# A change to a kernel

A Trainium2 kernel in Tile. Each change is traced through the code before it is run; then its result is given, and at the end why.

## The inputs

From the reference program:

~~~python
kernel_name = 'mk_gps_d1_gnn_r8_bff6d9'
~~~

The reference program's inputs, by name, type and shape:

~~~text
x: float32 [384, 1024]
src: int32 [12288]
dst: int32 [12288]
edge_type_5: int32 [12288]
L0_gnn_edge_type_weights: float32 [4]
L0_gnn_wq: float32 [1024, 1024]
L0_gnn_bq: float32 [1024]
L0_gnn_wk: float32 [1024, 1024]
L0_gnn_bk: float32 [1024]
L0_gnn_wv: float32 [1024, 1024]
L0_gnn_bv: float32 [1024]
L0_gnn_wiq: float32 [1024, 1024]
L0_gnn_biq: float32 [1024]
L0_gnn_wik: float32 [1024, 1024]
L0_gnn_bik: float32 [1024]
L0_gnn_wiv: float32 [1024, 1024]
L0_gnn_biv: float32 [1024]
L0_gnn_wo: float32 [1024, 1024]
L0_gnn_bo: float32 [1024]
L0_mix_Wq: float32 [1024, 1024]
L0_mix_bq: float32 [1024]
L0_mix_Wk: float32 [1024, 1024]
L0_mix_bk: float32 [1024]
L0_mix_Wv: float32 [1024, 1024]
L0_mix_bv: float32 [1024]
L0_mix_Wo: float32 [1024, 1024]
L0_mix_bo: float32 [1024]
L0_ffn_base_W: float32 [1024, 1024]
L0_ffn_base_b: float32 [1024]
L0_ffn_disc_mu: float32 [8, 1024]
L0_ffn_disc_sigma: float32 [8, 1024]
L0_ffn_down_W: float32 [8, 1024, 64]
L0_ffn_down_b: float32 [8, 64]
L0_ffn_up_W: float32 [8, 64, 1024]
L0_ffn_up_b: float32 [8, 1024]
L0_ffn_conv_W: float32 [8, 1024, 1024]
L0_ffn_conv_b: float32 [8, 1024]
~~~

## The kernel

This version passes the check below.

~~~python
from contextlib import ExitStack
import numpy as np
import concourse.bass as bass
import concourse.tile as tile
from concourse import mybir
from concourse.masks import make_identity
F32 = mybir.dt.float32
F32R = mybir.dt.float32r
I32 = mybir.dt.int32
AF = mybir.ActivationFunctionType
ALU = mybir.AluOpType
AX = mybir.AxisListType
PSUM = bass.MemoryType.PSUM
DRAM = bass.MemoryType.DRAM
N = 384
D = 1024
E = 12288
NC = E // 128
H = 16
NE = 8
R = 64
KC = D // 128
TC = N // 128
WAVE = 4
EPS = 1e-5
NOEDGE = -8e30
MATS = ["mix_q", "mix_k", "mix_v", "mix_o", "wv", "wiv", "wq", "wk", "wiq", "wik", "wo", "base"]
BIAS_COLS = ["mix_bq", "mix_bk", "mix_bv", "bv", "bq", "bk", "biq", "bik", "biv"]
def bcast_rows(ap, offset, n, parts=128):
    return bass.AP(tensor=ap.tensor, offset=ap.offset + offset, ap=[[0, parts], [1, n]])
def gps_layer(tc, A, out):
    nc = tc.nc
    stack = ExitStack()
    pool = lambda name, bufs, **kw: stack.enter_context(tc.tile_pool(name=name, bufs=bufs, **kw))
    bc = lambda ap: ap.bitcast(F32)
    main = pool("main", 1)
    wp = pool("wp", 6)
    dram = pool("dram", 1, space=DRAM)
    psA = pool("psA", 2, space=PSUM)
    psS = pool("psS", 2, space=PSUM)
    psT = pool("psT", 2, space=PSUM)
    psO = pool("psO", 2, space=PSUM)
    def bank(p, name):
        return p.tile([128, 512], F32, tag="b", name=name)
    units = []
    for i in range(KC):
        units += [("mix_q", i), ("mix_k", i), ("mix_v", i)]
    units += [("mix_o", k) for k in range(KC)]
    for m in ["wv", "wiv", "wq", "wk"]:
        units += [(m, k) for k in range(KC)]
    for j in range(KC):
        units += [("wiq", j), ("wik", j)]
    units += [("wo", k) for k in range(KC)]
    pos = {u: i for i, u in enumerate(units)}
    ready = {}
    def split(hi, lo, src):
        nc.scalar.copy(hi, src)
        nc.vector.tensor_tensor(lo, src, bc(hi), op=ALU.subtract)
    def load_unit(src, key, pool_=wp, tags=("wh", "wl"), bufs=None):
        raw = wp.tile([128, D], F32, tag="raw", name="raw", bufs=2)
        nc.sync.dma_start(raw, src)
        wh = pool_.tile([128, D], F32R, tag=tags[0], name="wh", bufs=bufs)
        wl = pool_.tile([128, D], F32R, tag=tags[1], name="wl", bufs=bufs)
        split(wh, wl, raw)
        ready[key] = (wh, wl)
    nxt = [0]
    def prefetch(upto):
        while nxt[0] < len(units) and nxt[0] <= upto:
            m, k = units[nxt[0]]
            load_unit(A["W"][MATS.index(m) * KC + k], units[nxt[0]])
            nxt[0] += 1
    def unit(m, k, ahead=4):
        prefetch(pos[(m, k)] + ahead)
        return ready[(m, k)]
    nc.scalar.preload_act_table_set("natural_log_exp_and_others")
    x = main.tile([128, TC, D], F32, name="x")
    for t, e in enumerate([nc.sync, nc.scalar, nc.gpsimd]):
        e.dma_start(x[:, t], A["x"][t * 128:(t + 1) * 128])
    prefetch(1)
    bcol = main.tile([128, len(BIAS_COLS), KC], F32, name="bcol")
    nc.scalar.dma_start(bcol, A["bcol"].rearrange("p (b k) -> p b k", k=KC))
    bias = lambda name, k: bcol[:, BIAS_COLS.index(name), k:k + 1]
    ident = main.tile([128, 128], F32, name="ident")
    make_identity(nc, ident)
    ones_f = main.tile([128, 128], F32, name="ones_f")
    nc.vector.memset(ones_f, 1.0)
    hsum = main.tile([128, 128], F32R, name="hsum")
    nc.vector.tensor_copy(hsum, ones_f)
    for r in range(2):
        nc.vector.tensor_scalar(hsum[r * 64:r * 64 + 64, (1 - r) * 64:(2 - r) * 64],
                                ones_f[r * 64:r * 64 + 64, :64], 0.0, None, op0=ALU.mult)
    eps = main.tile([128, 1], F32, name="eps")
    nc.vector.memset(eps, EPS)
    mask = main.tile([128, TC, N], F32, name="mask")
    xnh = main.tile([128, KC, N], F32R, tag="xoh", name="xnh")
    xnl = main.tile([128, KC, N], F32R, tag="xol", name="xnl")
    def rstd_of(var, sp, tag):
        ln = sp.tile([128, 1], F32, tag="ln" + tag, name="ln")
        nc.scalar.activation(ln, var, AF.Ln, bias=eps, scale=1.0)
        y = sp.tile([128, 1], F32, tag="y" + tag, name="y")
        nc.scalar.activation(y, ln, AF.Exp, scale=-0.5)
        ve = sp.tile([128, 1], F32, tag="ve" + tag, name="ve")
        nc.vector.tensor_scalar(ve, var, EPS, -0.5, op0=ALU.add, op1=ALU.mult)
        z = sp.tile([128, 1], F32, tag="z" + tag, name="z")
        nc.vector.scalar_tensor_tensor(z, y, ve, y, op0=ALU.mult, op1=ALU.mult)
        r = sp.tile([128, 1], F32, tag="r" + tag, name="r")
        nc.vector.scalar_tensor_tensor(r, z, 1.5, y, op0=ALU.add, op1=ALU.mult)
        return r
    def layernorm(src, dst, sp, tag=""):
        st = sp.tile([128, 2, 6], F32, tag="st" + tag, name="st")
        for c in range(2):
            nc.vector.bn_stats(st[:, c], src[:, c * 512:(c + 1) * 512])
        mv = sp.tile([128, 2], F32, tag="mv" + tag, name="mv")
        nc.vector.bn_aggr(mv, st)
        r = rstd_of(mv[:, 1:2], sp, tag)
        nc.vector.tensor_scalar(dst, src, mv[:, 0:1], r, op0=ALU.subtract, op1=ALU.mult)
    def transpose_tile(src, t, hi, lo, each=None):
        for g in range(2):
            pt = bank(psT, "ptx")
            for q in range(4):
                nc.tensor.transpose(pt[:, q * 128:(q + 1) * 128], src[:, (g * 4 + q) * 128:(g * 4 + q + 1) * 128], ident)
            p3 = pt.rearrange("p (q n) -> p q n", q=4)
            hd = hi[:, g * 4:g * 4 + 4, t * 128:(t + 1) * 128]
            nc.scalar.copy(hd, p3)
            nc.vector.tensor_tensor(lo[:, g * 4:g * 4 + 4, t * 128:(t + 1) * 128], p3, bc(hd), op=ALU.subtract)
            if each is not None:
                each(g, t, p3)
    def s_steps(ps, m, i, xh, xl, wide=N):
        wh, wl = unit(m, i)
        wh = wh.rearrange("p (k o) -> p k o", k=KC)
        wl = wl.rearrange("p (k o) -> p k o", k=KC)
        for k in range(KC):
            nc.tensor.matmul(ps[:, :N], lhsT=wh[:, k], rhs=xh[:, k], start=(k == 0), stop=False)
            nc.tensor.matmul(ps[:, :N], lhsT=wh[:, k], rhs=xl[:, k], start=False, stop=False)
            nc.tensor.matmul(ps[:, :N], lhsT=wl[:, k], rhs=xh[:, k], start=False, stop=(k == KC - 1))
            yield
    def drain(gen):
        for _ in gen:
            pass
    def m_step(ps, w, xh, xl, k, t, start, stop):
        wh, wl = w
        ts = slice(t * 128, (t + 1) * 128)
        for hf in range(2):
            hs = slice(hf * 512, (hf + 1) * 512)
            nc.tensor.matmul(ps[hf], lhsT=xh[:, k, ts], rhs=wh[:, hs], start=start, stop=False)
            nc.tensor.matmul(ps[hf], lhsT=xh[:, k, ts], rhs=wl[:, hs], start=False, stop=False)
        for hf in range(2):
            hs = slice(hf * 512, (hf + 1) * 512)
            nc.tensor.matmul(ps[hf], lhsT=xl[:, k, ts], rhs=wh[:, hs], start=False, stop=stop)
    def m_banks():
        return [[bank(p, "pm") for _ in range(2)] for p in (psA, psS, psO)]
    def m_type(m, xh, xl, done, tail=3):
        ps = m_banks()
        for k in range(KC - tail):
            w = unit(m, k)
            for t in range(TC):
                m_step(ps[t], w, xh, xl, k, t, k == 0, False)
            if k % 2 == 0:
                mask_go(1)
        ws = [unit(m, k, ahead=3) for k in range(KC - tail, KC)]
        for t in range(TC):
            for k in range(KC - tail, KC):
                m_step(ps[t], ws[k - KC + tail], xh, xl, k, t, k == 0, k == KC - 1)
            done(t, ps[t])
    def evac_s(ps, name, k, hi, lo):
        nc.scalar.activation(hi, ps[:, :N], AF.Identity, bias=bias(name, k), scale=1.0)
        nc.vector.scalar_tensor_tensor(lo, ps[:, :N], bias(name, k), bc(hi), op0=ALU.add, op1=ALU.subtract)
    table = dram.tile([N * N, 1], F32, name="table")
    mstack = ExitStack()
    mp = mstack.enter_context(tc.tile_pool(name="mp", bufs=2, side="right"))
    def mask_steps():
        ewb = mp.tile([128, 4], F32, name="ewb", bufs=1)
        nc.gpsimd.dma_start(ewb, bcast_rows(A["ew"], 0, 4))
        eT = mp.tile([128, 3, NC], I32, name="eT", bufs=1)
        nc.gpsimd.dma_start(eT, A["eT"].rearrange("p (a c) -> p a c", a=3))
        sp = mp.tile([128, 4, 4], F32, name="sp", bufs=1)
        nc.vector.tensor_scalar(sp[:, 0], ewb, -1.0, None, op0=ALU.mult)
        nc.vector.tensor_tensor(sp[:, 0], sp[:, 0], ewb, op=ALU.min)
        nc.scalar.activation(sp[:, 1], sp[:, 0], AF.Exp)
        nc.scalar.activation(sp[:, 2], sp[:, 1], AF.Ln, bias=1.0, scale=1.0)
        nc.vector.scalar_tensor_tensor(sp[:, 3], ewb, 0.0, sp[:, 2], op0=ALU.max, op1=ALU.add)
        w8 = mp.tile([128, 4], F32, name="w8", bufs=1)
        nc.vector.tensor_scalar(w8, sp[:, 3], 8.0, None, op0=ALU.mult)
        key = mp.tile([128, NC], F32, name="key", bufs=1)
        nc.vector.scalar_tensor_tensor(key, eT[:, 0], float(N), eT[:, 1], op0=ALU.mult, op1=ALU.add)
        typ = mp.tile([128, NC], F32, name="typ", bufs=1)
        nc.vector.tensor_copy(typ, eT[:, 2])
        val = mp.tile([128, NC], F32, name="val", bufs=1)
        tmp = mp.tile([128, NC], F32, name="tmp", bufs=1)
        nc.vector.tensor_scalar(val, typ, 0.0, w8[:, 3:4], op0=ALU.is_le, op1=ALU.mult)
        for t in range(4):
            nc.vector.tensor_scalar(tmp, typ, float(t + 1), w8[:, t:t + 1],
                                    op0=ALU.is_equal if t < 3 else ALU.is_ge, op1=ALU.mult)
            nc.vector.tensor_add(val, val, tmp)
        yield
        init = mp.tile([128, TC * N], F32, name="init", bufs=1)
        nc.gpsimd.memset(init, NOEDGE)
        w3 = mp.tile([128, 1], F32, name="w3", bufs=1)
        nc.vector.tensor_copy(w3, w8[:, 3:4])
        nc.gpsimd.dma_start(table.rearrange("(p m) o -> p (m o)", p=128), init)
        for t in range(TC):
            diag = bass.AP(tensor=table.tensor, offset=table.offset + t * 128 * (N + 1), ap=[[N + 1, 128], [1, 1]])
            nc.gpsimd.dma_start(diag, w3)
        up = mp.tile([128, WAVE * 128], F32, name="up", bufs=1)
        nc.gpsimd.memset(up, 1.0)
        nc.gpsimd.affine_select(up[:, :128], up[:, :128], pattern=[[1, 128]], base=0, channel_multiplier=-1,
                                compare_op=ALU.is_gt, fill=0.0)
        yield
        dep = mybir.DependencyInfo(mybir.DependencyClass.Sync, mybir.DependencyReason.DATA)
        dup = mp.tile([128, NC], F32, name="dup", bufs=1)
        idx = mp.tile([128, NC], I32, name="idx", bufs=1)
        prev = []
        for wv in range(NC // WAVE):
            gs = slice(wv * WAVE, (wv + 1) * WAVE)
            rs = mp.tile([128, 2, WAVE * 128], I32, name="rs")
            for i, n in enumerate(["src", "dst"]):
                nc.sync.dma_start(rs[:, i], bcast_rows(A[n], wv * WAVE * 128, WAVE * 128))
            rk = mp.tile([128, WAVE * 128], F32, name="rk", bufs=1)
            nc.vector.scalar_tensor_tensor(rk, rs[:, 0], float(N), rs[:, 1], op0=ALU.mult, op1=ALU.add)
            junk = mp.tile([128, WAVE * 128], F32, name="junk", bufs=1)
            for c in range(WAVE):
                L = (WAVE - c) * 128
                g = wv * WAVE + c
                nc.vector.scalar_tensor_tensor(junk[:, :L], rk[:, c * 128:], key[:, g:g + 1], up[:, :L],
                                               op0=ALU.is_equal, op1=ALU.mult, accum_out=dup[:, g:g + 1])
            nc.vector.scalar_tensor_tensor(idx[:, gs], dup[:, gs], float(N * N), key[:, gs], op0=ALU.mult, op1=ALU.add)
            cur = []
            for c in range(WAVE):
                g = wv * WAVE + c
                dma = nc.gpsimd.indirect_dma_start(
                    out=table, out_offset=bass.IndirectOffsetOnAxis(ap=idx[:, g:g + 1], axis=0),
                    in_=val[:, g:g + 1], in_offset=None, bounds_check=N * N - 1, oob_is_err=False)
                for o in cur:
                    tc.declare_no_dep(dma.ins, o.ins, reason="one wave writes each cell at most once")
                for o in prev:
                    tc.add_manual_dep(dma.ins, o.ins.name, dep, reason="a later edge wins")
                cur.append(dma)
            prev = cur
            yield
        rd = nc.gpsimd.dma_start(mask, table.rearrange("(t p m) o -> p t (m o)", p=128, t=TC))
        for o in prev:
            tc.add_manual_dep(rd.ins, o.ins.name, dep, reason="the last edges are in")
        yield
    masker = mask_steps()
    def mask_go(n=1):
        for _ in range(n):
            next(masker, None)
    with tc.tile_pool(name="early", bufs=2) as ep:
        xn = ep.tile([128, TC, D], F32, name="xn", bufs=1)
        for t in range(TC):
            layernorm(x[:, t], xn[:, t], ep)
        for t in range(TC):
            transpose_tile(xn[:, t], t, xnh, xnl)
        prefetch(4)
        brow = ep.tile([128, 2, D], F32, name="brow", bufs=1)
        for i in range(2):
            nc.gpsimd.dma_start(brow[:, i], bcast_rows(A["brow"], i * D, D))
        mask_go(2)
        for i in range(2):
            for t in range(TC):
                nc.gpsimd.tensor_tensor(x[:, t], x[:, t], brow[:, i], op=ALU.add)
        mh = main.tile([128, KC, N], F32R, tag="qh", name="mh")
        ml = main.tile([128, KC, N], F32R, tag="ql", name="ml")
        for i in range(KC):
            sq = []
            for m in "qk":
                ps = bank(psA, "ps")
                drain(s_steps(ps, "mix_" + m, i, xnh, xnl))
                s = ep.tile([128, N], F32, tag="sq" + m, name="sq")
                nc.scalar.activation(s, ps[:, :N], AF.Square, bias=bias("mix_b" + m, i), scale=1.0)
                sq.append(s)
            s2 = ep.tile([128, N], F32, name="s2")
            nc.vector.tensor_tensor(s2, sq[0], sq[1], op=ALU.add)
            ex = ep.tile([128, N], F32, name="ex")
            nc.scalar.activation(ex, s2, AF.Exp, scale=-0.5)
            eh = ep.tile([128, N], F32R, name="eh")
            nc.vector.tensor_copy(eh, ex)
            el = ep.tile([128, N], F32R, name="el")
            nc.vector.tensor_tensor(el, ex, bc(eh), op=ALU.subtract)
            pv = bank(psS, "pv")
            drain(s_steps(pv, "mix_v", i, xnh, xnl))
            pc = bank(psO, "pc")
            nc.tensor.matmul(pc[:, :N], lhsT=hsum, rhs=eh, start=True, stop=False)
            nc.tensor.matmul(pc[:, :N], lhsT=hsum, rhs=el, start=False, stop=True)
            vb = ep.tile([128, N], F32, name="vb")
            nc.scalar.activation(vb, pv[:, :N], AF.Identity, bias=bias("mix_bv", i), scale=1.0)
            cv = ep.tile([128, N], F32, name="cv")
            nc.vector.tensor_tensor(cv, vb, pc[:, :N], op=ALU.mult)
            split(mh[:, i], ml[:, i], cv)
            mask_go(1)
        def done_mix(t, ps):
            for hf in range(2):
                xs = x[:, t, hf * 512:(hf + 1) * 512]
                nc.vector.tensor_tensor(xs, ps[hf], xs, op=ALU.add)
        m_type("mix_o", mh, ml, done_mix)
    vstack = ExitStack()
    vk = vstack.enter_context(tc.tile_pool(name="vk", bufs=1))
    vh = vk.tile([128, KC, N], F32R, tag="vh", name="vh")
    vl = vk.tile([128, KC, N], F32R, tag="vl", name="vl")
    vst = vk.tile([128, TC, H, 128], F32R, name="vst")
    def proj(m, b, hi, lo):
        for i in range(KC):
            ps = bank(psA, "ps")
            drain(s_steps(ps, m, i, xnh, xnl))
            evac_s(ps, b, i, hi[:, i], lo[:, i])
            mask_go(1)
    proj("wv", "bv", vh, vl)
    def done_v(t, ps):
        for hf in range(2):
            p3 = ps[hf].rearrange("p (h d) -> p h d", d=64)
            hd = vst[:, t, hf * 8:(hf + 1) * 8, 0:64]
            nc.scalar.copy(hd, p3)
            nc.vector.tensor_tensor(vst[:, t, hf * 8:(hf + 1) * 8, 64:128], p3, bc(hd), op=ALU.subtract)
    m_type("wiv", vh, vl, done_v)
    qh = main.tile([128, KC, N], F32R, tag="qh", name="qh")
    ql = main.tile([128, KC, N], F32R, tag="ql", name="ql")
    proj("wq", "bq", qh, ql)
    kh = vk.tile([128, KC, N], F32R, tag="vh", name="kh")
    kl = vk.tile([128, KC, N], F32R, tag="vl", name="kl")
    proj("wk", "bk", kh, kl)
    mask_go(NC)
    mstack.close()
    oh = main.tile([128, KC, N], F32R, tag="xoh", name="oh")
    ol = main.tile([128, KC, N], F32R, tag="xol", name="ol")
    astack = ExitStack()
    ap = astack.enter_context(tc.tile_pool(name="ap", bufs=2, side="right"))
    def head_steps(h, q2, k2, ot):
        r = slice(64 * (h % 2), 64 * (h % 2) + 64)
        o = slice(64 - 64 * (h % 2), 128 - 64 * (h % 2))
        nm = ap.tile([128, TC], F32, name="nm")
        sm = ap.tile([128, TC], F32, name="sm")
        rc = ap.tile([128, TC], F32, name="rc")
        pn = []
        for n in range(TC):
            ns = slice(n * 128, (n + 1) * 128)
            ps = bank(psS, "psc")
            for i, (a, b) in enumerate([(0, 0), (0, 1), (1, 0)]):
                nc.tensor.matmul(ps[:, :N], lhsT=q2[a][r, ns], rhs=k2[b][r], start=(i == 0), stop=(i == 2))
            p = ap.tile([128, N], F32, tag="p", name="p", bufs=6)
            nc.vector.tensor_tensor_reduce(out=p, in0=ps[:, :N], in1=mask[:, n], scale=-0.125, scalar=3e38,
                                           op0=ALU.add, op1=ALU.min, accum_out=nm[:, n:n + 1])
            nc.scalar.activation(p, p, AF.Exp, bias=nm[:, n:n + 1], scale=-1.0, accum_out=sm[:, n:n + 1])
            nc.vector.reciprocal(rc[:, n:n + 1], sm[:, n:n + 1])
            nc.vector.tensor_scalar(p, p, rc[:, n:n + 1], None, op0=ALU.mult)
            pn.append(p)
            yield
        yield "softmax"
        pT = []
        for mt in range(TC):
            pt = bank(psT, "pt")
            for n in range(TC):
                nc.tensor.transpose(pt[:, n * 128:(n + 1) * 128], pn[n][:, mt * 128:(mt + 1) * 128], ident)
            ph = ap.tile([128, N], F32R, tag="ph", name="ph", bufs=3)
            nc.scalar.copy(ph, pt[:, :N])
            pl = ap.tile([128, N], F32R, tag="pl", name="pl", bufs=4)
            nc.vector.tensor_tensor(pl, pt[:, :N], bc(ph), op=ALU.subtract)
            pT.append((ph, pl))
            yield
        yield "transposed"
        po = bank(psO, "po")
        for mt in range(TC):
            for i in range(2):
                nc.tensor.matmul(po[:, :N], lhsT=vst[:, mt, h], rhs=pT[mt][i], start=(mt == 0 and i == 0),
                                 stop=(mt == TC - 1 and i == 1))
            yield
        bt = ap.tile([128, N], F32, name="bt")
        nc.scalar.copy(bt[r], po[o, :N])
        nc.vector.scalar_tensor_tensor(ot[r], po[r, :N], bias("biv", h // 2)[r], bt[r], op0=ALU.add, op1=ALU.add)
        yield "done"
    def until(gen, stop):
        for s in gen:
            if s == stop:
                return
    def mix_gens(a, b, na=1, nb=1):
        la = lb = True
        while la or lb:
            for _ in range(na):
                if la:
                    s = next(a, "end")
                    la = s is None
            for _ in range(nb):
                if lb:
                    s = next(b, "end")
                    lb = s is None
    def chain(*gens):
        for g in gens:
            yield from g
    def part(gen):
        for s in gen:
            if s is not None:
                return
            yield
    def qk_tiles(m):
        return [ap.tile([128, N], F32R, tag=m + s, name=m + s) for s in "hl"]
    def attention_stages(j, q2, k2):
        ot = ap.tile([128, N], F32, name="ot", bufs=1)
        a = head_steps(2 * j, q2, k2, ot)
        b = head_steps(2 * j + 1, q2, k2, ot)
        def first():
            yield from part(a)
        def second():
            yield from part(b)
            yield from part(a)
            yield from part(a)
        def third():
            yield from part(b)
            yield from part(b)
        def finish():
            split(oh[:, j], ol[:, j], ot)
        return first, second, third, finish
    prev = None
    for j in range(KC):
        q2 = qk_tiles("q")
        k2 = qk_tiles("k")
        for m, dst, bn, src in (("wiq", q2, "biq", (qh, ql)), ("wik", k2, "bik", (kh, kl))):
            ps = bank(psA, "ps")
            mm = s_steps(ps, m, j, *src)
            if prev is None:
                drain(mm)
            elif m == "wiq":
                mix_gens(prev[0](), mm, 1, 2)
            else:
                mix_gens(prev[1](), mm, 1, 1)
                drain(prev[2]())
            evac_s(ps, bn, j, dst[0], dst[1])
        if prev is not None:
            prev[3]()
        prev = attention_stages(j, q2, k2)
    EARLY = 5
    pw = [[bank(psA, "pm") for _ in range(2)]]
    def wo_early():
        for k in range(EARLY):
            m_step(pw[0], unit("wo", k), oh, ol, k, 0, k == 0, False)
            yield
    we = wo_early()
    mix_gens(prev[0](), part(we), 1, 1)
    drain(prev[1]())
    drain(we)
    drain(prev[2]())
    prev[3]()
    pw += [[bank(p, "pm") for _ in range(2)] for p in (psS, psO)]
    for k in range(EARLY):
        for t in (1, 2):
            m_step(pw[t], ready[("wo", k)], oh, ol, k, t, k == 0, False)
    astack.close()
    vstack.close()
    lp = pool("lp", 1)
    x2h = main.tile([128, KC, N], F32R, tag="qh", name="x2h")
    x2l = main.tile([128, KC, N], F32R, tag="ql", name="x2l")
    ds8 = lp.tile([128, 2, NE, KC], F32, name="ds8")
    nc.gpsimd.dma_start(ds8, A["disc"].rearrange("p (a e k) -> p a e k", a=2, e=NE))
    iv = lp.tile([128, NE, KC], F32, name="iv")
    nc.vector.tensor_tensor(iv, ds8[:, 1], ds8[:, 1], op=ALU.mult)
    nc.vector.reciprocal(iv, iv)
    mi = lp.tile([128, NE, KC], F32, name="mi")
    nc.vector.tensor_tensor(mi, ds8[:, 0], iv, op=ALU.mult)
    mmi = lp.tile([128, NE, KC], F32, name="mmi")
    nc.vector.tensor_tensor(mmi, ds8[:, 0], mi, op=ALU.mult)
    iota = lp.tile([128, NE], F32, name="iota")
    for e in range(NE):
        nc.gpsimd.memset(iota[:, e:e + 1], float(e))
    baseb = lp.tile([65, D], F32, name="baseb")
    nc.gpsimd.dma_start(baseb[64:65], A["brow"][2:3])
    sums = lp.tile([128, 2, TC, KC], F32, name="sums")
    def stats(g, t, p3):
        nc.vector.tensor_reduce(sums[:, 0, t, g * 4:g * 4 + 4], p3, axis=AX.X, op=ALU.add)
        s = lp.tile([128, 4, 128], F32, name="sqx", bufs=2)
        nc.scalar.activation(s, p3, AF.Square)
        nc.vector.tensor_reduce(sums[:, 1, t, g * 4:g * 4 + 4], s, axis=AX.X, op=ALU.add)
    def done_wo(t, ps):
        for hf in range(2):
            xs = x[:, t, hf * 512:(hf + 1) * 512]
            nc.vector.tensor_tensor(xs, ps[hf], xs, op=ALU.add)
        xn2 = lp.tile([128, D], F32, name="xn2", bufs=2)
        layernorm(x[:, t], xn2, lp)
        transpose_tile(xn2, t, x2h, x2l, stats)
    for t in range(TC):
        for k in range(EARLY, KC):
            m_step(pw[t], unit("wo", k), oh, ol, k, t, False, k == KC - 1)
        done_wo(t, pw[t])
    m12 = lp.tile([128, 2, KC], F32, name="m12")
    nc.vector.tensor_tensor(m12, sums[:, :, 0], sums[:, :, 1], op=ALU.add)
    nc.vector.tensor_tensor(m12, m12, sums[:, :, 2], op=ALU.add)
    nc.vector.tensor_scalar(m12[:, 0], m12[:, 0], -2.0 / N, None, op0=ALU.mult)
    nc.vector.tensor_scalar(m12[:, 1], m12[:, 1], 1.0 / N, None, op0=ALU.mult)
    t1 = lp.tile([128, NE, KC], F32, name="t1")
    t2 = lp.tile([128, NE, KC], F32, name="t2")
    nc.vector.tensor_tensor(t1, mi, m12[:, 0:1].broadcast_to([128, NE, KC]), op=ALU.mult)
    nc.vector.tensor_tensor(t2, iv, m12[:, 1:2].broadcast_to([128, NE, KC]), op=ALU.mult)
    nc.vector.tensor_tensor(t1, t1, t2, op=ALU.add)
    nc.vector.tensor_tensor(t1, t1, mmi, op=ALU.add)
    le = lp.tile([128, NE], F32, name="le")
    nc.vector.tensor_reduce(le, t1, axis=AX.X, op=ALU.add)
    pls = bank(psT, "pls")
    nc.tensor.matmul(pls[:, :NE], lhsT=ones_f, rhs=le, start=True, stop=True)
    loss = lp.tile([128, NE], F32, name="loss")
    nc.vector.tensor_scalar(loss, pls[:, :NE], 1.0 / D, None, op0=ALU.mult)
    lmin = lp.tile([128, 1], F32, name="lmin")
    nc.vector.tensor_reduce(lmin, loss, axis=AX.X, op=ALU.min)
    cand = lp.tile([128, NE], F32, name="cand")
    nc.vector.tensor_scalar(cand, loss, lmin, float(NE), op0=ALU.is_gt, op1=ALU.mult)
    nc.vector.tensor_tensor(cand, cand, iota, op=ALU.add)
    ef = lp.tile([128, 1], F32, name="ef")
    nc.vector.tensor_reduce(ef, cand, axis=AX.X, op=ALU.min)
    ei = lp.tile([128, 1], I32, name="ei")
    nc.vector.tensor_copy(ei, ef)
    ex_reg = nc.sync.value_load(ei[0:1, 0:1], min_val=0, max_val=NE - 1)
    pick = lambda a: a[bass.ds(ex_reg, 1)]
    for k in range(KC):
        load_unit(A["W"][MATS.index("base") * KC + k], ("base", k), *((wp,) if k < 5 else (lp, ("bh", "bl"), 3)))
    pb = m_banks()
    def base(t):
        for k in range(KC):
            m_step(pb[t], ready[("base", k)], x2h, x2l, k, t, k == 0, False)
    base(0)
    base(1)
    dn = lp.tile([128, KC, R], F32, name="dn")
    nc.sync.dma_start(dn, pick(A["down"]).rearrange("o p (k r) -> p (o k) r", k=KC))
    dbv = lp.tile([R, 1], F32, name="dbv")
    nc.sync.dma_start(dbv, pick(A["downb"]).rearrange("o r u -> (o r) u"))
    dh = lp.tile([128, KC, R], F32R, name="dh")
    dl = lp.tile([128, KC, R], F32R, name="dl")
    split(dh, dl, dn)
    un = lp.tile([128, KC, R + 1], F32, name="un")
    nc.sync.dma_start(un, pick(A["up"]).rearrange("o p (k r) -> p (o k) r", k=KC))
    uh = lp.tile([128, KC, R + 1], F32R, name="uh")
    ul = lp.tile([128, KC, R + 1], F32R, name="ul")
    split(uh, ul, un)
    cb = lp.tile([65, D], F32, name="cb")
    nc.gpsimd.memset(cb[0:64], 0.0)
    nc.sync.dma_start(cb[64:65], pick(A["convb"]))
    nc.vector.tensor_tensor(cb[64:65], cb[64:65], baseb[64:65], op=ALU.add)
    hps = bank(psT, "hps")
    for k in range(KC):
        nc.tensor.matmul(hps[:R, :N], lhsT=dh[:, k], rhs=x2h[:, k], start=(k == 0), stop=False)
        nc.tensor.matmul(hps[:R, :N], lhsT=dh[:, k], rhs=x2l[:, k], start=False, stop=False)
        nc.tensor.matmul(hps[:R, :N], lhsT=dl[:, k], rhs=x2h[:, k], start=False, stop=(k == KC - 1))
    hr = lp.tile([R, N], F32, name="hr")
    nc.scalar.activation(hr, hps[:R, :N], AF.Relu, bias=dbv, scale=1.0)
    hh = lp.tile([R + 1, N], F32R, name="hh")
    hl = lp.tile([R + 1, N], F32R, name="hl")
    nc.vector.tensor_copy(hh[R:R + 1], ones_f[R:R + 1, 0:1].broadcast_to([1, N]))
    nc.vector.tensor_scalar(hl[R:R + 1], bc(hh[R:R + 1]), 0.0, None, op0=ALU.mult)
    split(hh[:R], hl[:R], hr)
    base(2)
    pM = [bank(psT, "pM") for _ in range(2)]
    for k in range(KC):
        load_unit(pick(A["conv"])[:, k * 128:(k + 1) * 128].rearrange("o p d -> (o p) d"), ("conv", k))
        ch, cl = ready[("conv", k)]
        for i, (a, b) in enumerate([(uh, ch), (uh, cl), (ul, ch)]):
            for hf in range(2):
                nc.tensor.matmul(pM[hf][:R + 1], lhsT=a[:, k], rhs=b[:, hf * 512:(hf + 1) * 512],
                                 start=(k == 0 and i == 0), stop=(k == KC - 1 and i == 2))
    mm = lp.tile([R + 1, D], F32, name="mm")
    Mh = lp.tile([R + 1, D], F32R, name="Mh")
    Ml = lp.tile([R + 1, D], F32R, name="Ml")
    for hf in range(2):
        hs = slice(hf * 512, (hf + 1) * 512)
        nc.vector.tensor_tensor(mm[:, hs], pM[hf][:R + 1], cb[:, hs], op=ALU.add)
        split(Mh[:, hs], Ml[:, hs], mm[:, hs])
    for t in range(TC):
        ts = slice(t * 128, (t + 1) * 128)
        ot = lp.tile([128, D], F32, name="ot", bufs=2)
        for hf in range(2):
            hs = slice(hf * 512, (hf + 1) * 512)
            for i, (a, b) in enumerate([(hh, Mh), (hh, Ml), (hl, Mh)]):
                nc.tensor.matmul(pb[t][hf], lhsT=a[:, ts], rhs=b[:, hs], start=False, stop=(i == 2))
            nc.vector.tensor_tensor(ot[:, hs], pb[t][hf], x[:, t, hs], op=ALU.add)
            nc.sync.dma_start(out[ts, hs], ot[:, hs])
    stack.close()
def _rows(w):
    return w.reshape(KC * 128, D)
def _layouts(i):
    s = lambda w: w.reshape(KC, 128, KC, 128).transpose(2, 1, 0, 3)
    g = lambda n: np.asarray(i[n])
    mats = {
        "mix_q": s(g("L0_mix_Wq")), "mix_k": s(g("L0_mix_Wk")), "mix_v": s(g("L0_mix_Wv")), "mix_o": g("L0_mix_Wo"),
        "wv": s(g("L0_gnn_wv").T), "wiv": g("L0_gnn_wiv").T, "wq": s(g("L0_gnn_wq").T), "wk": s(g("L0_gnn_wk").T),
        "wiq": s(g("L0_gnn_wiq").T), "wik": s(g("L0_gnn_wik").T), "wo": g("L0_gnn_wo").T,
        "base": g("L0_ffn_base_W").T,
    }
    W = np.concatenate([np.ascontiguousarray(mats[m]).reshape(KC, 128, D) for m in MATS])
    names = ["L0_" + ("mix_" + b[4:] if b.startswith("mix_") else "gnn_" + b) for b in BIAS_COLS]
    bcol = np.stack([g(n).reshape(KC, 128) for n in names]).transpose(2, 0, 1).reshape(128, -1)
    brow = np.stack([g("L0_mix_bo"), g("L0_gnn_bo"), g("L0_ffn_base_b")])
    col = lambda n: g(n).reshape(NC, 128).T
    eT = np.concatenate([col("src"), col("dst"), col("edge_type_5")], axis=1)
    disc = np.stack([g("L0_ffn_disc_mu"), g("L0_ffn_disc_sigma")]).reshape(2, NE, KC, 128).transpose(3, 0, 1, 2)
    down = g("L0_ffn_down_W").reshape(NE, KC, 128, R).transpose(0, 2, 1, 3).reshape(NE, 128, KC * R)
    up = np.concatenate([g("L0_ffn_up_W"), g("L0_ffn_up_b")[:, None]], axis=1)
    up = up.reshape(NE, R + 1, KC, 128).transpose(0, 3, 2, 1).reshape(NE, 128, KC * (R + 1))
    conv = g("L0_ffn_conv_W").transpose(0, 2, 1)
    return {
        "x": g("x"), "src": g("src"), "dst": g("dst"), "eT": eT, "ew": g("L0_gnn_edge_type_weights"), "W": W,
        "bcol": bcol, "brow": brow, "disc": disc.reshape(128, -1), "down": down,
        "downb": g("L0_ffn_down_b").reshape(NE, R, 1), "up": up, "conv": conv, "convb": g("L0_ffn_conv_b"),
    }
def kernel(**inputs):
    import concourse.bacc as bacc
    from concourse.bass_utils import run_bass_kernel_spmd
    arrays = {"in_" + n: np.ascontiguousarray(a) for n, a in _layouts(inputs).items()}
    nc = bacc.Bacc("TRN2", target_bir_lowering=False, num_devices=1)
    aps = {n[3:]: nc.dram_tensor(n, a.shape, mybir.dt.from_np(a.dtype), kind="ExternalInput").ap()
           for n, a in arrays.items()}
    out = nc.dram_tensor("out", (N, D), F32, kind="ExternalOutput").ap()
    with tile.TileContext(nc) as tc:
        gps_layer(tc, aps, out)
    r = run_bass_kernel_spmd(nc, [arrays], core_ids=[0])
    return r.results[0]["out"]
~~~

## The check

Each version is built for the chip and then run in the instruction-level simulator with its race detector on. The run must end, and the outputs must be finite and agree with the reference within bounds. A version can fail by a data race, a semaphore race, a deadlock, NaN or inf, wrong values, a read of memory that it has not written, or a refusal by the build. The simulator fills memory that was never written with NaN and refuses most reads of bytes that still belong to an earlier tile. Tile gives a tile its slot at its first write; tiles of one tag take their slots in the order in which the code first writes them, while other ready work may be reordered; a deadlock over slots is found when the kernel is built.

## Change 1, to the kernel above

~~~diff
--- before.py
+++ after.py
@@ -12,6 +12,7 @@
 AX = mybir.AxisListType
 PSUM = bass.MemoryType.PSUM
 DRAM = bass.MemoryType.DRAM
+ORDERED = {mybir.EngineType.PE, mybir.EngineType.DVE, mybir.EngineType.Activation}
 N = 384
 D = 1024
 E = 12288
@@ -31,6 +32,7 @@
 def gps_layer(tc, A, out):
     nc = tc.nc
     stack = ExitStack()
+    stack.enter_context(tc.manual_schedule(engines=ORDERED))
     pool = lambda name, bufs, **kw: stack.enter_context(tc.tile_pool(name=name, bufs=bufs, **kw))
     bc = lambda ap: ap.bitcast(F32)
     main = pool("main", 1)
~~~

### Trace

1. The diff has two hunks.
   - Hunk 1 adds a module constant, `ORDERED`, naming PE, DVE and Activation.
   - Hunk 2 enters `tc.manual_schedule(engines=ORDERED)` on `stack`, ahead of every pool, so it covers the whole layer until `stack.close()`. No shape, tag, bank, index or DMA is altered. SP and Pool are not in the set.

2. What is altered is the order. The lines that implement `manual_schedule` are not printed. By its name and argument, the three listed engines keep the order in which the code issues to them. ScalarE and VectorE queues are FIFO, and matmuls complete in program order (the Trainium skill, PSUM page). A stalled instruction therefore holds everything written after it on its engine. The question becomes: does any tile's first write, in code order, need a slot that only later code frees?

3. Early weight units use tags `wh`/`wl` with 6 slots and `unit(..., ahead=4)`. At position p, units up to p+4 are written, so unit p+4 takes the slot of p-2. In phase one, `mix_q,0` writes units 0..4; `mix_k,0` writes 5; `mix_v,0` writes 6 into the slot of 0, whose matmuls were issued earlier. No later reader is involved.

4. `m_type` with tail 3: k=4 has written up to m+8. Then `ahead=3` at k=6 writes m+9 into the slot of m+3, and k=7 writes m+10 into the slot of m+4. Both were fully read in the first loop. The live set m+5..m+10 is exactly 6. The next stage's first unit writes m+11 and m+12 into the slots of m+5 and m+6, read by the tail. This stage fits in code order.

5. Attention loop: tag `p` has 6 buffers. Head a takes 3, head b takes 3, and the next pair's first write follows both heads' transposes in code. `ph` has 3 and `pl` has 4; `second` finishes a's `po` before `third` transposes b. `psA` holds one projection bank at a time from two. These are consistent in code order.

6. Start of `wo`: the last `s_steps("wik", 7)` prefetches four ahead, giving wo0..wo3. The six slots then cover wik6, wik7, wo0..wo3.

7. `wo_early` runs inside `mix_gens(prev[0](), part(we), 1, 1)`:
   - trip 1: head 14 row tile 0, then `unit("wo", 0)` writes wo4 into wik6's slot.
   - trip 2: row tile 1, then k=1 writes wo5 into wik7's slot.
   - trip 3: row tile 2, then k=2 writes wo6. This is the seventh of wo0..wo6, so it needs wo0's slot.
   - trip 4: k=3 writes wo7, needing wo1's slot.

8. Who still reads wo0? After `prev[3]()` the code has `for k in range(EARLY): for t in (1, 2): m_step(pw[t], ready[("wo", k)], ...)`. Those matmuls read wo0's `wh` and `wl`, so wo0 is not free until they are done. They are issued well after the wo6 load.

9. Can the engines reach them? On ScalarE, `nc.scalar.copy(hi, src)` of wo6 waits for wo0's slot. Behind it in ScalarE's order stand head 15's `nc.scalar.activation(p, p, AF.Exp, ...)` from `drain(prev[1]())`. On TensorE, head 15's `nc.tensor.transpose(pt..., pn[n]..., ident)`, which needs that Exp, stands before the t=1,2 matmuls. Head 14's `ph` copies are stuck as well. The loop is: wo6 copy, release of wo0, TensorE m_step t=1, head 15 transposes, head 15 Exp, wo6 copy.

10. Is there an escape through the free engines? SP only loads `raw`, which has its own 2 slots; Pool has nothing in this chain. `ready[("wo", k)]` reuses the same tile rather than reloading it. In the unchanged version, other ready ScalarE work may pass the waiting copy, so Exp proceeds and wo0 frees. The new line takes that freedom away.

11. The remaining stretch: base units 0..4 in `wp` take the slots of wo2..wo6, all read earlier in code. Base 5..7 use `bh`/`bl` with 3 buffers. Conv units follow `base(2)`. `pw` banks are emptied by `done_wo` before `pb` is written. Nothing else cycles there.

12. Ranking: the slot cycle at wo6 is fixed by code order and does not depend on timing, and slot cycles are found when the kernel is built. No race or value fault is introduced, since dependencies are still tracked. The remaining doubt is whether `manual_schedule` truly pins these engines to code order. The forecast is a deadlock over the `wh` slot of wo6.

Verdict before the run: it deadlocks (chance of passing: 4 in 100).

### Result

The version deadlocked.

~~~text
DeadlockException: Deadlock detected!
Tile wh_4497 (needed by I-4499, InstTensorCopy from kernel.py::59) is waiting for a slot of tag 'wh' (without tag= or offset=, a tile's tag is its name) of pool 'wp' (bufs=6); all of that tag's slots are held by wh_4056, wh_4119, wh_4257, wh_4320, wh_4455, wh_4476.
Tile raw_4929 (needed by I-4930, InstDMACopy from kernel.py::63) is waiting for a slot of tag 'raw' (without tag= or offset=, a tile's tag is its name) of pool 'wp' (bufs=2); all of that tag's slots are held by raw_4495, raw_4507.
Tile psc_4546 (needed by I-4547, InstMatmult from kernel.py::340) is waiting for a slot of tag 'b' of pool 'psS' (bufs=2); all of that tag's slots are held by psc_4528, psc_4537.
If the tiles on a line above must be live at the same time, raise bufs= for their tag or give some of them another tag.
  line 608, in kernel: with tile.TileContext(nc) as tc:
~~~

## Trying a fix

Steps 7 to 9 found it: wh_4497 is wo6, and the six holders are wo0 to wo5. raw_4929 and psc_4546 wait downstream. Step 6 misnames one slot: wiq7, not wik6, precedes wik7. The early prefetch must stop at wo5 until the t=1,2 matmuls are issued.

~~~diff
--- before.py
+++ after.py
@@ -433,5 +433,5 @@
     def wo_early():
         for k in range(EARLY):
-            m_step(pw[0], unit("wo", k), oh, ol, k, 0, k == 0, False)
+            m_step(pw[0], unit("wo", k, ahead=EARLY - k), oh, ol, k, 0, k == 0, False)
             yield
     we = wo_early()
~~~

Each early call now reaches exactly wo5, so wo0 to wo5 fill six slots. Its two new loads replace wiq7 and wik7, already read in code. The final wo loop loads wo6 and wo7 after all readers of wo0 and wo1. Base units then replace wo2 to wo6, also read. The bank counts stay as they were. The remaining risk is a cycle hidden in the tail or through SP and Pool, which keep their freedom. Chance of passing: 90 in 100.

The patched version passed the check.

The run confirms that holding the early calls at wo5 removes the slot cycle and that no further deadlock was hidden behind it; the patched version was not run on a chip. The patch cures the fault and keeps `manual_schedule` with all three engines. It gives up the loads of wo6 and wo7 during the early pass, which move to the final `wo` loop. The code shows no second place to mend.

## Why change 1 failed

The deciding rule is that, on engines held to code order, a tile's first write must not wait for a slot whose last reader itself depends on work that stands behind that write. A last reader later in code does no harm where it does not itself stand behind that write on the same engine and needs none of that work. The rule follows from the code and the message. Before the change nothing in the code pinned the engines to code order: other ready work could pass the waiting copy, so the second pass over `ready` could still run and free the slot.

On a chip. The build stops while the instructions are being ordered, so no program exists and nothing reaches a chip.

The trace in hindsight. The forecast was right, and steps 7 to 9 decided it. Step 3 is false in "`mix_q,0` writes units 0..4": `prefetch(1)` and `prefetch(4)` had already written them. Step 6 is false in "wik6, wik7, wo0..wo3": the first of the six is wiq7. Step 7 repeats it in "writes wo4 into wik6's slot".

Step 9 follows only the ScalarE arm. It omits the wo6 subtract on VectorE, which stands before head 15's `tensor_tensor_reduce` and explains the `psS` line; TensorE stops at a score matmul, before the transposes. Step 2 rested on unprinted scheduler lines and read the rule from a name. The message and the pass of the patched version fit that reading, which answers step 12's doubt.

To carry over. When a change fixes engines to code order, check each first write that takes a slot of a rotating tag, prefetches above all. The last reader of the tile it displaces should stand earlier in code or, if it comes later, must not itself stand behind that write on the same held engine and must need nothing that stands behind that write on a held engine. Count a second pass over the same tiles, as through `ready`, among the readers.
